# A change to a kernel

A Trainium2 kernel in Tile for eight cores. Each change is traced through the code before it is run; then its result is given, and at the end why.

## The inputs

From the reference program:

~~~python
kernel_name = 'mk_seq_postln_d1_jaxref_r8_0e9e3f'
~~~

The reference program's inputs, by name, type and shape, before any split over the cores:

~~~text
L0_attn_x: bfloat16 [4, 1024, 256]
L0_attn_Wq: bfloat16 [256, 2048]
L0_attn_Wk: bfloat16 [256, 512]
L0_attn_Wv: bfloat16 [256, 512]
L0_attn_Wo: bfloat16 [2048, 256]
L0_ffn_gate_w: bfloat16 [8, 256]
L0_ffn_w_up: bfloat16 [704, 256]
L0_ffn_w_gate: bfloat16 [704, 256]
L0_ffn_w_down: bfloat16 [256, 704]
L0_ffn_up_A: bfloat16 [8, 16, 256]
L0_ffn_up_B: bfloat16 [8, 704, 16]
L0_ffn_gate_A: bfloat16 [8, 16, 256]
L0_ffn_gate_B: bfloat16 [8, 704, 16]
L0_ffn_down_A: bfloat16 [8, 16, 704]
L0_ffn_down_B: bfloat16 [8, 256, 16]
~~~

## The kernel

This version passes the check below.

~~~python
from contextlib import ExitStack
import ml_dtypes
import numpy as np
import concourse.bass as bass
import concourse.tile as tile
from concourse import mybir
BF = mybir.dt.bfloat16
F32 = mybir.dt.float32
U32 = mybir.dt.uint32
H16 = mybir.dt.float16
ACT = mybir.ActivationFunctionType
ALU = mybir.AluOpType
AX = mybir.AxisListType
EN = mybir.EngineType
SCALE = 1.0 / float(np.sqrt(128.0))
NEG = -1e30
EPS = 1e-5
def input_shard_spec():
    return {"L0_attn_x": (("core_a", "core_b"), None, None)}
def _masks():
    r = np.arange(128)[:, None] % 64
    j = np.arange(64)[None, :]
    cur = np.where(j <= r, 0.0, NEG)
    prev = np.where(j > r, 0.0, NEG)
    none = np.full((128, 64), NEG)
    even = np.concatenate([cur, prev], 1)
    odd = np.concatenate([prev, cur], 1)
    first = np.concatenate([cur, none], 1)
    norm = np.concatenate([even, even, odd, odd], 1)
    firsts = np.concatenate([np.concatenate([first, first, odd, odd], 1), norm], 0)
    return norm.astype(ml_dtypes.bfloat16), firsts.astype(ml_dtypes.bfloat16)
def kernel(tc, ins, outs):
    nc = tc.nc
    x = ins["L0_attn_x"][0]
    Wq, Wk, Wv, Wo = (ins["L0_attn_" + n] for n in ("Wq", "Wk", "Wv", "Wo"))
    g = lambda n: ins["L0_ffn_" + n]
    out = outs[0][:, :, :].flatten_outer_dims()
    pid = nc.partition_id()
    par = pid % 2
    norm, firsts = _masks()
    c_mask = nc.inline_tensor(norm, name="c_mask")
    c_first = nc.inline_tensor(firsts, name="c_first")
    c_ident = nc.inline_tensor(np.eye(128).astype(ml_dtypes.bfloat16), name="c_ident")
    c_ident2 = nc.inline_tensor(np.tile(np.eye(64), (2, 2)).astype(ml_dtypes.bfloat16), name="c_ident2")
    c_identh = nc.inline_tensor(np.eye(128).astype(np.float16), name="c_identh")
    c_identf = nc.inline_tensor(np.eye(128).astype(np.float32), name="c_identf")
    c_iota = nc.inline_tensor(np.tile((np.arange(128) // 16)[None, :], (128, 1)).astype(np.float16), name="c_iota")
    osel = np.zeros((8, 2, 8), np.float32)
    for p in range(8):
        osel[p, :, p ^ 1] = 1.0
    c_osel = nc.inline_tensor(osel.reshape(16, 8), name="c_osel")
    groups = [list(range(8))]
    with ExitStack() as es:
        P1 = es.enter_context(tc.tile_pool(name="p1", bufs=1))
        W = es.enter_context(tc.tile_pool(name="work", bufs=2))
        W3 = es.enter_context(tc.tile_pool(name="work3", bufs=3))
        PB = es.enter_context(tc.tile_pool(name="psb", bufs=2, space=bass.MemoryType.PSUM))
        PS = es.enter_context(tc.tile_pool(name="pss", bufs=4, space=bass.MemoryType.PSUM))
        def big():
            return PB.tile([128, 1024], F32, name="big", tag="big")
        def small(dt=F32):
            return PS.tile([128, 512 if dt == F32 else 1024], dt, name="small" + str(dt)[-4:], tag="small")
        es.enter_context(tc.manual_schedule(engines={EN.PE, EN.Activation, EN.DVE, EN.Pool}))
        xs = P1.tile([128, 5, 256], BF, name="xs")
        ident = P1.tile([128, 128], BF, name="ident")
        ident2 = P1.tile([128, 128], BF, name="ident2")
        wk = P1.tile([128, 2, 512], BF, name="wk")
        wq = P1.tile([128, 2, 2048], BF, name="wq")
        wv = P1.tile([128, 2, 512], BF, name="wv")
        maskf = P1.tile([128, 512], BF, name="maskf")
        mask = P1.tile([128, 512], BF, name="mask")
        identh = P1.tile([128, 128], H16, name="identh")
        warm = P1.tile([128, 512], BF, name="warm")
        nc.vector.memset(warm[:], 0.0)
        tiny = P1.tile([128, 1], F32, name="tiny")
        nc.vector.memset(tiny[:], 0.0)
        Wr = lambda w: w.rearrange("(c p) n -> p c n", p=128)
        nc.sync.dma_start(out=xs[:, 0, :], in_=x[384:512, :])
        nc.scalar.dma_start(out=ident[:], in_=c_ident[:, :])
        nc.sync.dma_start(out=xs[:, 1:5, :], in_=x[bass.ds(par * 512, 512), :].rearrange("(t p) d -> p t d", p=128))
        nc.scalar.dma_start(out=wk[:], in_=Wr(Wk[:, :]))
        nc.scalar.dma_start(out=wq[:, :, 0:512], in_=Wr(Wq[:, 0:512]))
        nc.scalar.activation(out=tiny[:], in_=tiny[:], func=ACT.Exp)
        nc.sync.dma_start(out=maskf[:], in_=c_first[bass.ds(par * 128, 128), :])
        nc.sync.dma_start(out=ident2[:], in_=c_ident2[:, :])
        nc.sync.dma_start(out=wq[:, :, 512:1024], in_=Wr(Wq[:, 512:1024]))
        nc.sync.dma_start(out=wv[:], in_=Wr(Wv[:, :]))
        nc.sync.dma_start(out=mask[:], in_=c_mask[:, :])
        nc.sync.dma_start(out=wq[:, :, 1024:1536], in_=Wr(Wq[:, 1024:1536]))
        nc.sync.dma_start(out=identh[:], in_=c_identh[:, :])
        nc.sync.dma_start(out=wq[:, :, 1536:2048], in_=Wr(Wq[:, 1536:2048]))
        ubs = P1.tile([64, 8, 11, 16], BF, name="ubs")
        gbs = P1.tile([64, 8, 11, 16], BF, name="gbs")
        for t, n in ((ubs, "up_B"), (gbs, "gate_B")):
            nc.sync.dma_start(out=t[:].rearrange("p e l r -> p e (l r)"),
                              in_=g(n).rearrange("e (p l) r -> p e (l r)", l=11))
        dbs = P1.tile([64, 8, 4, 16], BF, name="dbs")
        nc.sync.dma_start(out=dbs[:].rearrange("p e l r -> p e (l r)"),
                          in_=g("down_B").rearrange("e (p l) r -> p e (l r)", l=4))
        wo = P1.tile([128, 16, 256], BF, name="wo")
        nc.sync.dma_start(out=wo[:], in_=Wo[:, :].rearrange("(h p) n -> p h n", p=128))
        gws = P1.tile([8, 256], BF, name="gws")
        nc.sync.dma_start(out=gws[:], in_=g("gate_w")[:, :])
        wds = P1.tile([128, 3, 64], BF, name="wds")
        nc.sync.dma_start(out=wds[:, 0:2, :], in_=g("w_down")[:, 640:704].rearrange("(c p) h -> p c h", p=128))
        nc.sync.dma_start(out=wds[:, 2, :], in_=g("down_A").rearrange("e r h -> (e r) h")[:, 640:704])
        identf = P1.tile([128, 128], F32, name="identf")
        nc.sync.dma_start(out=identf[:], in_=c_identf[:, :])
        iota = P1.tile([128, 128], H16, name="iota")
        nc.sync.dma_start(out=iota[:], in_=c_iota[:, :])
        oselt = P1.tile([2, 8], F32, name="oselt")
        nc.sync.dma_start(out=oselt[:], in_=c_osel[bass.ds(pid * 2, 2), :])
        mhalf = P1.tile([128, 4], F32, name="mhalf")
        nc.gpsimd.memset(mhalf[:], -0.5)
        eb9 = P1.tile([2, 1], F32, name="eb9")
        nc.gpsimd.memset(eb9[:], float(np.e))
        def evac(e, o, i):
            if e == "a":
                nc.scalar.copy(out=o, in_=i)
            else:
                nc.vector.tensor_copy(out=o, in_=i)
        mm = nc.tensor.matmul
        wps = big()
        for _ in range(8):
            mm(wps[:, 0:512], warm[:, 0:128], warm[:], start=True, stop=True, skip_group_check=True)
        xT = P1.tile([128, 2, 640], BF, name="xT")
        for c in range(2):
            ps = small(BF)
            for t in range(5):
                nc.tensor.transpose(ps[:, t * 128:(t + 1) * 128], xs[:, t, c * 128:(c + 1) * 128], ident[:])
            evac("av"[c], xT[:, c, :], ps[:, 0:640])
        kT = P1.tile([128, 4, 832], H16, name="kT")
        vA = P1.tile([128, 4, 512], H16, name="vA")
        vB = P1.tile([128, 4, 512], H16, name="vB")
        qT = P1.tile([128, 4, 8, 4, 64], H16, name="qT")
        def kproj(h):
            def f(e):
                ps = small()
                for c in range(2):
                    mm(ps[:], wk[:, c, h * 128:(h + 1) * 128], xT[:, c, 128:640], start=c == 0, stop=c == 1)
                pv = ps[:].rearrange("p (m a j) -> p m a j", m=4, a=2)
                evac("a", kT[:, h, 0:256].rearrange("p (m j) -> p m j", m=4), pv[:, :, 0, :])
                evac("v", kT[:, h, 320:576].rearrange("p (m j) -> p m j", m=4), pv[:, :, 1, :])
            return f
        def khalo(e):
            ps = small()
            for h in range(4):
                for c in range(2):
                    mm(ps[:, h * 64:(h + 1) * 64], wk[:, c, h * 128:(h + 1) * 128], xT[:, c, 64:128],
                       start=c == 0, stop=c == 1)
            evac(e, kT[:, :, 256:320], ps[:, 0:256].rearrange("p (h j) -> p h j", h=4))
        def kpair(h, n):
            if n % 2 == 0:
                o, st = (n // 2) * 64, 256
            else:
                o, st = ((n - 1) // 2) * 64, 320
            return kT[:, h, o:o + 2 * st].rearrange("p (a b) -> p a b", a=2)[:, :, 0:64]
        def vproj(m):
            def f(e):
                ps = small()
                for c in range(2):
                    mm(ps[:], xT[:, c, (m + 1) * 128:(m + 2) * 128], wv[:, c, :], start=c == 0, stop=c == 1)
                if m >= 0:
                    evac(e, vA[:, m, :], ps[:])
                    nc.gpsimd.tensor_copy(out=vB[0:64, m, :], in_=vA[0:64, m, :])
                    if m < 3:
                        nc.gpsimd.tensor_copy(out=vB[64:128, m + 1, :], in_=vA[64:128, m, :])
                else:
                    evac(e, vB[64:128, 0, :], ps[64:128, :])
            return f
        def qproj(h, r):
            def f(e):
                hq = h * 4 + r
                ps = small()
                for c in range(2):
                    mm(ps[:], wq[:, c, hq * 128:(hq + 1) * 128], xT[:, c, 128:640], start=c == 0, stop=c == 1)
                o, i = qT[:, h, :, r, :], ps[:].rearrange("p (n j) -> p n j", n=8)
                if e == "a":
                    nc.scalar.mul(out=o, in_=i, mul=SCALE)
                else:
                    nc.vector.tensor_scalar(out=o, in0=i, scalar1=SCALE, scalar2=None, op0=ALU.mult)
            return f
        wuT = P1.tile([128, 2, 704], BF, name="wuT")
        wgT = P1.tile([128, 2, 704], BF, name="wgT")
        wdT = P1.tile([128, 6, 256], BF, name="wdT")
        daT = P1.tile([128, 6, 128], BF, name="daT")
        ubT = P1.tile([128, 704], BF, name="ubT")
        gbT = P1.tile([128, 704], BF, name="gbT")
        dbT = P1.tile([128, 256], BF, name="dbT")
        aaT = P1.tile([128, 2, 2, 128], BF, name="aaT")
        gwT = P1.tile([128, 2, 8], BF, name="gwT")
        nc.sync.dma_start_transpose(out=wuT[:], in_=g("w_up")[:, :])
        nc.sync.dma_start_transpose(out=wgT[:], in_=g("w_gate")[:, :])
        for i, n in enumerate(("up_A", "gate_A")):
            nc.sync.dma_start_transpose(out=aaT[:, i, :, :], in_=g(n).rearrange("e r h -> (e r) h"))
        nc.sync.dma_start_transpose(out=wdT[:, 0:5, :], in_=g("w_down")[:, 0:640])
        nc.sync.dma_start_transpose(out=daT[:, 0:5, :], in_=g("down_A").rearrange("e r h -> (e r) h")[:, 0:640])
        def prep_d(e):
            ps = small(BF)
            for o in (0, 64):
                for c in range(3):
                    nc.tensor.transpose(ps[o:o + 64, c * 128:(c + 1) * 128], wds[:, c, :], ident[:])
            evac(e, wdT[:, 5, :], ps[:, 0:256])
            evac(e, daT[:, 5, :], ps[:, 256:384])
        srs = {}
        def prep_b0(s, d, L):
            sr = P1.tile([64, L, 8, 16], BF, name="sr" + d.name)
            nc.gpsimd.tensor_copy(out=sr[:].rearrange("p l e r -> p e l r"), in_=s[:])
            srs[d.name] = sr
        def prep_b(d, L):
            def f(e):
                sr = srs[d.name]
                ps = small(BF)
                for l in range(L):
                    nc.tensor.transpose(ps[:, l * 64:(l + 1) * 64], sr[:, l, :, :].rearrange("p e r -> p (e r)"), ident[0:64, 0:64])
                evac(e, d[:].rearrange("p (q l) -> p q l", l=L), ps[:, 0:L * 64].rearrange("p (l q) -> p q l", l=L))
            return f
        def prep_g(e):
            ps = small(BF)
            for c in range(2):
                nc.tensor.transpose(ps[:, c * 8:(c + 1) * 8], gws[:, c * 128:(c + 1) * 128], ident[0:8, 0:8])
            evac(e, gwT[:], ps[:, 0:16].rearrange("p (c e) -> p c e", c=2))
        aT = P1.tile([128, 16, 512], H16, name="aT")
        units = [(hf, h) for hf in range(2) for h in range(4)]
        St, Nm, Ex, Sm, Pn_, PT_, O_ = ({} for _ in range(7))
        def att_s(u):
            hf, h = units[u]
            S = St[u] = big()
            for b in range(2):
                mk = maskf if (hf == 0 and b == 0) else mask
                hb = slice(b * 64, (b + 1) * 64)
                mm(S[:, b * 512:(b + 1) * 512], ident2[hb, :], mk[hb, :], start=True, stop=True, skip_group_check=True)
            for t in range(8):
                n, rp = hf * 4 + t // 2, t % 2
                mm(S[:, t * 128:(t + 1) * 128].rearrange("p (a b) -> p a b", a=2),
                   qT[:, h, n, rp * 2:rp * 2 + 2, :].rearrange("p a b -> p (a b)"),
                   kpair(h, n), start=False, stop=True, skip_group_check=True)
        def att_r(u):
            nm = Nm[u] = W3.tile([128, 8], F32, name="nm")
            nc.vector.tensor_reduce(out=nm[:], in_=St[u][:].rearrange("p (t k) -> p t k", t=8), axis=AX.X, op=ALU.max, negate=True)
        def att_x(u, a, b):
            if a == 0:
                Ex[u] = W3.tile([128, 8, 128], H16, name="Pt")
                Sm[u] = W3.tile([128, 8], F32, name="sm")
            for t in range(a, b):
                nc.scalar.activation(out=Ex[u][:, t, :], in_=St[u][:, t * 128:(t + 1) * 128], func=ACT.Exp,
                                     bias=Nm[u][:, t:t + 1], scale=1.0, accum_out=Sm[u][:, t:t + 1])
        def att_n(u, split=8):
            rc = W3.tile([128, 8], F32, name="rc")
            Pn = Pn_[u] = W3.tile([128, 8, 128], H16, name="Pn")
            nc.vector.reciprocal(out=rc[:], in_=Sm[u][:])
            for eng, ts in ((nc.vector, slice(split, 8)), (nc.gpsimd, slice(0, split))):
                if ts.start == ts.stop:
                    continue
                w = ts.stop - ts.start
                eng.tensor_tensor(out=Pn[:, ts, :], in0=Ex[u][:, ts, :],
                                  in1=rc[:, ts].unsqueeze(2).to_broadcast([128, w, 128]), op=ALU.mult)
        def att_t(u):
            pp = small(H16)
            for t in range(8):
                nc.tensor.transpose(pp[:, t * 128:(t + 1) * 128], Pn_[u][:, t, :], identh[:])
            PT = PT_[u] = W3.tile([128, 4, 256], H16, name="PT")
            nc.vector.tensor_copy(out=PT[:].rearrange("p a b -> p (a b)"), in_=pp[:])
        def att_v(u, es_="av"):
            hf, h = units[u]
            for b in range(2):
                O = small()
                for i in range(2):
                    n = hf * 4 + b * 2 + i
                    v = vA[:, (n - 1) // 2, :] if n % 2 else vB[:, n // 2, :]
                    mm(O[:, i * 256:(i + 1) * 256], v[:, h * 128:(h + 1) * 128], PT_[u][:, b * 2 + i, :], start=True, stop=True)
                n0 = hf * 4 + b * 2
                evac(es_[b], aT[:, h * 4:(h + 1) * 4, n0 * 64:(n0 + 2) * 64].rearrange("p r (n j) -> p n r j", n=2),
                     O[:].rearrange("p (n r j) -> p n r j", n=2, r=4))
        yh = P1.tile([128, 4, 256], H16, name="yh")
        yT = P1.tile([128, 2, 512], H16, name="yT")
        mT = P1.tile([128, 2, 512], H16, name="mT")
        md = P1.tile([128, 512], H16, name="md")
        m8 = P1.tile([128, 4, 8], F32, name="m8")
        lmx = P1.tile([2, 2], F32, name="lmx")
        both = P1.tile([2, 2, 2], F32, name="both")
        ones2 = P1.tile([2, 128], F32, name="ones2")
        nc.vector.memset(ones2[:], 1.0)
        ones1 = P1.tile([128, 1], F32, name="ones1")
        nc.vector.memset(ones1[:], 1.0)
        eb8 = P1.tile([128, 8], F32, name="eb8")
        nc.gpsimd.memset(eb8[:], float(np.e))
        eP = P1.tile([128, 4, 2], F32, name="eP")
        z = P1.tile([128, 2, 2, 512], BF, name="z")
        st = {}
        def ln_s(tag, r):
            n = r.shape[1]
            bs = W.tile([128, n, 6], F32, name="bs" + tag)
            for t in range(n):
                nc.vector.bn_stats(out=bs[:, t, :], in_=r[:, t, :])
            return bs
        def ln_t(tag, bs):
            n = bs.shape[1]
            ag = W.tile([128, n, 2], F32, name="ag" + tag)
            for t in range(n):
                nc.vector.bn_aggr(out=ag[:, t, :], in_=bs[:, t, :])
            ve = W.tile([128, n], F32, name="ve" + tag)
            nc.vector.tensor_scalar(out=ve[:], in0=ag[:, :, 1], scalar1=EPS, scalar2=None, op0=ALU.add)
            rs = W.tile([128, n], F32, name="rs" + tag)
            nc.gpsimd.tensor_tensor(out=rs[:], in0=ve[:], in1=mhalf[:, 0:n], op=ALU.pow)
            return ag, rs
        def ln_b(r, ag, rs, o, t):
            nc.vector.tensor_scalar(out=o, in0=r[:, t, :], scalar1=ag[:, t, 0:1], scalar2=rs[:, t:t + 1],
                                    op0=ALU.subtract, op1=ALU.mult)
        def wo_p(p, a, b):
            if a == 0:
                st["wo", p] = small()
            ps = st["wo", p]
            for hq in range(a, b):
                for t in range(2):
                    ts = slice((p * 2 + t) * 128, (p * 2 + t + 1) * 128)
                    mm(ps[:, t * 256:(t + 1) * 256], aT[:, hq, ts], wo[:, hq, :], start=hq == 0 and t == 0, stop=hq == 15,
                       skip_group_check=True)
        def post_a(p):
            r = W.tile([128, 2, 256], F32, name="r1")
            nc.vector.tensor_tensor(out=r[:], in0=st["wo", p][:].rearrange("p (t d) -> p t d", t=2),
                                    in1=xs[:, p * 2 + 1:p * 2 + 3, :], op=ALU.add)
            st["ln", p] = r
        def post_a1(p):
            st["bs", p] = ln_s("1", st["ln", p])
        def post_a2(p):
            st["ln", p] = (st["ln", p], *ln_t("1", st["bs", p]))
        def post_b(p):
            for t in range(2):
                ln_b(*st["ln", p], yh[:, p * 2 + t, :], t)
        def post_c(p):
            ps = small(H16)
            for t in range(2):
                for c in range(2):
                    nc.tensor.transpose(ps[:, c * 256 + t * 128:c * 256 + (t + 1) * 128], yh[:, p * 2 + t, c * 128:(c + 1) * 128], identh[:])
            nc.scalar.copy(out=yT[:, :, p * 256:(p + 1) * 256], in_=ps[:, 0:512].rearrange("p (c j) -> p c j", c=2))
        def post_d(p):
            ps = small()
            for t in range(2):
                ts = slice((p * 2 + t) * 128, (p * 2 + t + 1) * 128)
                for c in range(2):
                    mm(ps[:, t * 8:(t + 1) * 8], yT[:, c, ts], gwT[:, c, :], start=c == 0, stop=c == 1)
            i8 = W.tile([128, 2, 8], U32, name="i8")
            lg = ps[:, 0:16].rearrange("p (t e) -> p t e", t=2)
            for t in range(2):
                nc.vector.max(out=m8[:, p * 2 + t, :], in_=lg[:, t, :])
            for t in range(2):
                nc.vector.max_index(out=i8[:, t, :], in_max=m8[:, p * 2 + t, :], in_values=lg[:, t, :])
            idf = W.tile([128, 2, 2], F32, name="idf")
            nc.vector.tensor_copy(out=idf[:], in_=i8[:, :, 0:2])
            oh = W.tile([128, 4, 128], H16, name="oh")
            for t in range(2):
                for k in range(2):
                    nc.vector.tensor_scalar(out=oh[:, k * 2 + t, :], in0=iota[:], scalar1=idf[:, t, k:k + 1], scalar2=2.0,
                                            op0=ALU.is_equal, op1=ALU.mult)
            st["oh", p] = oh
        def post_e(p):
            oh = st["oh", p]
            hs = slice(p * 256, (p + 1) * 256)
            ps = small(H16)
            for i in range(4):
                nc.tensor.transpose(ps[:, i * 128:(i + 1) * 128], oh[:, i, :], identh[:])
            pt = small()
            for t in range(2):
                nc.tensor.transpose(pt[0:2, t * 128:(t + 1) * 128], m8[:, p * 2 + t, 0:2], identf[:])
            nc.scalar.copy(out=mT[:, :, hs], in_=ps[:, 0:512].rearrange("p (k j) -> p k j", k=2))
            nc.vector.tensor_tensor(out=md[:, hs], in0=mT[:, 1, hs], in1=mT[:, 0, hs], op=ALU.subtract)
            st["pt", p] = pt
        def post_m(p):
            nc.vector.tensor_reduce(out=lmx[:, p:p + 1], in_=st["pt", p][0:2, 0:256], axis=AX.X, op=ALU.max)
        def post_z(p):
            hs = slice(p * 256, (p + 1) * 256)
            ps = small()
            for i in range(2):
                for c in range(2):
                    mm(ps[:, i * 256:(i + 1) * 256], aaT[:, i, c, :], yT[:, c, hs], start=c == 0, stop=c == 1)
            pv = ps[:].rearrange("p (i j) -> p i j", i=2)
            for k, m in enumerate((mT[:, 0, hs], md[:, hs])):
                nc.vector.tensor_tensor(out=z[:, :, k, hs], in0=pv, in1=m.unsqueeze(1).to_broadcast([128, 2, 256]), op=ALU.mult)
        hT = P1.tile([128, 2, 2, 5, 256], BF, name="hT")
        hl = P1.tile([128, 2, 256], BF, name="hl")
        cP = P1.tile([128, 4, 2], F32, name="cP")
        ug = {}
        def up0(p, g):
            hs = slice(p * 256, (p + 1) * 256)
            if g < 2:
                t = big()
                ug[p, g] = (t[:, 0:512], t[:, 512:1024])
            else:
                ug[p, g] = (small()[:, :], small()[:, :])
            pairs = ((ug[p, g][0], wuT, ubT), (ug[p, g][1], wgT, gbT))
            for o, wT, _ in pairs:
                for jj in range(2):
                    j = g * 2 + jj
                    oo = o[:, jj * 256:(jj + 1) * 256]
                    for c in range(2):
                        if j < 5:
                            mm(oo, wT[:, c, j * 128:(j + 1) * 128], yT[:, c, hs], start=c == 0 and jj == 0, stop=c == 1, skip_group_check=True)
                        else:
                            for k in range(2):
                                mm(oo[k * 64:(k + 1) * 64, :], wT[:, c, 640:704], yT[:, c, hs], start=False, stop=c == 1, skip_group_check=True)
        def up0z(p, g):
            hs = slice(p * 256, (p + 1) * 256)
            for i, bT in enumerate((ubT, gbT)):
                o = ug[p, g][i]
                for jj in range(2):
                    j = g * 2 + jj
                    oo = o[:, jj * 256:(jj + 1) * 256]
                    if j < 5:
                        mm(oo, bT[:, j * 128:(j + 1) * 128], z[:, i, 0, hs], start=False, stop=True, skip_group_check=True)
                    else:
                        for k in range(2):
                            mm(oo[k * 64:(k + 1) * 64, :], bT[:, 640:704], z[:, i, 0, hs], start=False, stop=True, skip_group_check=True)
                        mm(oo[64:128, :], bT[:, 640:704], z[:, i, 1, hs], start=False, stop=True, skip_group_check=True)
        def up1(p, g):
            hs = slice(p * 256, (p + 1) * 256)
            for i, bT in enumerate((ubT, gbT)):
                for jj in range(2 if g < 2 else 1):
                    j = g * 2 + jj
                    mm(ug[p, g][i][:, jj * 256:(jj + 1) * 256], bT[:, j * 128:(j + 1) * 128], z[:, i, 1, hs],
                       start=False, stop=True, skip_group_check=True)
        def act(p, g, k):
            u, gg = ug[p, g]
            n = 256 if (g == 2 and k == 1) else 512
            su = W3.tile([128, 512], BF, name="su")
            nc.scalar.activation(out=su[:, 0:n], in_=u[:, 0:n], func=ACT.Silu)
            if g < 2:
                nc.vector.tensor_tensor(out=hT[:, p, k, g * 2:g * 2 + 2, :].rearrange("p a b -> p (a b)"), in0=gg, in1=su[:], op=ALU.mult)
            else:
                nc.vector.tensor_tensor(out=hT[:, p, k, 4, :], in0=gg[:, 0:256], in1=su[:, 0:256], op=ALU.mult)
                if k == 0:
                    nc.vector.tensor_tensor(out=hl[:, p, :], in0=gg[:, 256:512], in1=su[:, 256:512], op=ALU.mult)
        zk = P1.tile([128, 2, 2, 256], BF, name="zk")
        def down_a(p):
            hs = slice(p * 256, (p + 1) * 256)
            da = [small() for _ in range(2)]
            for k in range(2):
                for j in range(5):
                    mm(da[k][:, 0:256], daT[:, j, :], hT[:, p, k, j, :], start=j == 0, stop=False)
            for k in range(2):
                mm(da[k][:, 0:256], daT[k * 64:(k + 1) * 64, 5, :], hl[k * 64:(k + 1) * 64, p, :], start=False, stop=True)
            for k in range(2):
                nc.vector.tensor_tensor(out=zk[:, p, k, :], in0=da[k][:, 0:256], in1=mT[:, k, hs], op=ALU.mult)
        def down_b(p, t):
            ps = st["dn", p, t] = [small() for _ in range(2)]
            ts = slice(t * 128, (t + 1) * 128)
            for k in range(2):
                for j in range(5):
                    mm(ps[k][:, 0:256], hT[:, p, k, j, ts], wdT[:, j, :], start=j == 0, stop=False)
            for k in range(2):
                mm(ps[k][:, 0:256], hl[k * 64:(k + 1) * 64, p, ts], wdT[k * 64:(k + 1) * 64, 5, :], start=False, stop=False)
            for k in range(2):
                mm(ps[k][:, 0:256], zk[:, p, k, ts], dbT[:], start=False, stop=True)
        def down_c(p, t):
            ps = st["dn", p, t]
            tt = p * 2 + t
            r = W.tile([128, 1, 256], F32, name="r2")
            nc.vector.scalar_tensor_tensor(out=r[:, 0, :], in0=ps[1][:, 0:256], scalar=cP[:, tt, 1:2], in1=yh[:, tt, :], op0=ALU.mult, op1=ALU.add)
            nc.vector.scalar_tensor_tensor(out=r[:, 0, :], in0=ps[0][:, 0:256], scalar=cP[:, tt, 0:1], in1=r[:, 0, :], op0=ALU.mult, op1=ALU.add)
            st["l2", p, t] = (r, *ln_t("2", ln_s("2", r)))
        kproj(0)("a")
        khalo("v")
        for r in range(4):
            qproj(0, r)("av"[r % 2])
        att_s(0)
        att_r(0)
        kproj(1)("a")
        att_x(0, 0, 2)
        qproj(1, 0)("v")
        qproj(1, 1)("a")
        att_x(0, 2, 5)
        qproj(1, 2)("v")
        qproj(1, 3)("v")
        fill = [vproj(-1), vproj(0), vproj(1), kproj(2)] + [qproj(2, r) for r in range(4)]
        fill += [vproj(2), vproj(3), kproj(3)] + [qproj(3, r) for r in range(4)]
        fill += [prep_g, prep_b(ubT, 11), prep_b(gbT, 11), prep_b(dbT, 4), prep_d]
        def nf(e):
            if fill:
                fill.pop(0)(e)
        for i in range(8):
            if i > 1:
                att_t(i - 2)
            if i < 7:
                att_s(i + 1)
            if i > 0:
                att_n(i - 1, {1: 2, 6: 6, 7: 4}.get(i, 8))
            if i < 7:
                att_r(i + 1)
            if i == 4:
                wo_p(0, 0, 8)
            if i == 5:
                wo_p(0, 8, 12)
            if i == 6:
                post_a(0)
                post_a1(0)
                post_a2(0)
            if i == 7:
                post_b(0)
                wo_p(1, 0, 4)
            att_x(i, 5 if i == 0 else 0, 8 if i == 0 else 3)
            if i < 2:
                nf("v")
                nf("a")
            if i > 0:
                att_x(i, 3, 6)
            if i > 1:
                att_v(i - 2, "aa" if i == 7 else "av")
            if i == 5:
                wo_p(0, 12, 16)
            if i == 7:
                post_c(0)
            if i > 0:
                att_x(i, 6, 8)
            if i < 2:
                nf("v")
                nf("a")
                nf("v")
                nf("a")
                nf("v")
                if i == 0:
                    nf("a")
            else:
                nf("v" if i % 2 else "a")
            if i == 2:
                prep_b0(ubs, ubT, 11)
            if i == 3:
                prep_b0(gbs, gbT, 11)
                prep_b0(dbs, dbT, 4)
            if i == 7:
                post_d(0)
        nc.scalar.activation(out=tiny[:], in_=tiny[:], func=ACT.Silu)
        att_t(6)
        att_n(7, 4)
        wo_p(1, 4, 8)
        post_e(0)
        att_v(6, "aa")
        while fill:
            nf("a")
        post_z(0)
        att_t(7)
        up0(0, 0)
        att_v(7, "av")
        wo_p(1, 8, 12)
        up0z(0, 0)
        wo_p(1, 12, 16)
        post_a(1)
        post_a1(1)
        act(0, 0, 0)
        post_a2(1)
        up0(0, 1)
        up0z(0, 1)
        act(0, 1, 0)
        post_b(1)
        up1(0, 0)
        act(0, 0, 1)
        post_c(1)
        up0(0, 2)
        post_d(1)
        up0z(0, 2)
        act(0, 2, 0)
        up1(0, 1)
        act(0, 1, 1)
        post_e(1)
        up1(0, 2)
        act(0, 2, 1)
        up0(1, 0)
        post_z(1)
        post_m(0)
        post_m(1)
        def bcast2(v, o):
            dg = W.tile([2, 2], F32, name="dg")
            nc.vector.tensor_scalar(out=dg[:], in0=identf[0:2, 0:2], scalar1=v, scalar2=None, op0=ALU.mult)
            mm(o, ones2[:], dg[:], start=True, stop=True)
        nc.vector.tensor_tensor(out=both[:, 0, 0:1], in0=lmx[:, 0:1], in1=lmx[:, 1:2], op=ALU.max)
        up0z(1, 0)
        ps = small()
        bcast2(both[:, 0, 0:1], ps[:, 0:2])
        act(1, 0, 0)
        dP = P1.tile([128, 4, 2], F32, name="dP")
        nc.vector.tensor_tensor(out=dP[:], in0=m8[:, :, 0:2], in1=ps[:, 0:2].unsqueeze(1).to_broadcast([128, 4, 2]), op=ALU.subtract)
        nc.gpsimd.tensor_tensor(out=eP[:].rearrange("p t k -> p (t k)"), in0=eb8[:], in1=dP[:].rearrange("p t k -> p (t k)"), op=ALU.pow)
        down_a(0)
        up0(1, 1)
        up0z(1, 1)
        ps = small()
        for t in range(4):
            mm(ps[0:2, 0:1], eP[:, t, :], ones1[:], start=t == 0, stop=t == 3)
        nc.vector.tensor_copy(out=both[:, 0, 1:2], in_=ps[0:2, 0:1])
        every = P1.tile([2, 8, 2], F32, name="every")
        with tc.collective(replica_groups=groups, shared_outs=[every[:]], sems=1) as cc:
            (recv,) = cc.sems
            cc.remote_dma_broadcast_einops(every[:], both[:, 0, :], remote_sem=recv, repeat="R p f -> S p R f")
            act(1, 1, 0)
            up1(1, 0)
            act(1, 0, 1)
            up0(1, 2)
            up0z(1, 2)
            act(1, 2, 0)
            up1(1, 1)
            act(1, 1, 1)
            cc.wait_inc(recv, 16, acquire=[every[:]])
        ot = P1.tile([2, 2, 8], F32, name="ot")
        nc.vector.tensor_tensor(out=ot[:], in0=every[:].rearrange("p r f -> p f r"), in1=oselt[:].unsqueeze(1).to_broadcast([2, 2, 8]), op=ALU.mult)
        nc.vector.tensor_reduce(out=both[:, 1, :], in_=ot[:], axis=AX.X, op=ALU.add)
        dm = P1.tile([2, 1], F32, name="dm")
        nc.vector.tensor_scalar(out=dm[:], in0=both[:, 1, 0:1], scalar1=both[:, 0, 0:1], scalar2=80.0, op0=ALU.subtract, op1=ALU.min)
        fe = P1.tile([2, 1], F32, name="fe")
        nc.gpsimd.tensor_tensor(out=fe[:], in0=eb9[:], in1=dm[:], op=ALU.pow)
        up1(1, 2)
        act(1, 2, 1)
        tot = P1.tile([2, 1], F32, name="tot")
        nc.vector.scalar_tensor_tensor(out=tot[:], in0=both[:, 1, 1:2], scalar=fe[:], in1=both[:, 0, 1:2], op0=ALU.mult, op1=ALU.add)
        cf = P1.tile([2, 1], F32, name="cf")
        nc.vector.reciprocal(out=cf[:], in_=tot[:])
        mine = [P1.tile([128, 256], BF, name="mine%d" % t) for t in range(4)]
        allo = [P1.tile([128, 8, 256], BF, name="allo%d" % t) for t in range(4)]
        with tc.collective(replica_groups=groups, shared_outs=[a[:] for a in allo], sems=4) as cc:
            def send(p, t):
                tt = p * 2 + t
                ln_b(*st["l2", p, t], mine[tt][:], 0)
                cc.remote_dma_broadcast_einops(allo[tt][:], mine[tt][:], remote_sem=cc.sems[tt], repeat="R p f -> S p R f")
            down_b(0, 0)
            ps = small()
            bcast2(cf[:], ps[:, 0:2])
            nc.vector.tensor_tensor(out=cP[:], in0=eP[:], in1=ps[:, 0:2].unsqueeze(1).to_broadcast([128, 4, 2]), op=ALU.mult)
            down_c(0, 0)
            down_b(0, 1)
            down_c(0, 1)
            send(0, 0)
            down_a(1)
            send(0, 1)
            down_b(1, 0)
            down_c(1, 0)
            down_b(1, 1)
            down_c(1, 1)
            send(1, 0)
            send(1, 1)
            for tt in range(4):
                cc.wait_inc(cc.sems[tt], 16, acquire=[allo[tt][:]])
                nc.sync.dma_start(out=out[:, :].rearrange("(r t p) d -> t p r d", r=8, t=4)[tt], in_=allo[tt][:])
~~~

## The check

Each version is built for the chip and then run in the instruction-level simulator with its race detector on. The run must end, and the outputs must be finite and agree with the reference within bounds. A version can fail by a data race, a semaphore race, a deadlock, NaN or inf, wrong values, a read of memory that it has not written, or a refusal by the build. The simulator fills memory that was never written with NaN and refuses most reads of bytes that still belong to an earlier tile. Tile gives a tile its slot at its first write; tiles of one tag take their slots in the order in which the code first writes them, while other ready work may be reordered; a deadlock over slots is found when the kernel is built.

## Change 1, to the kernel above

~~~diff
--- before.py
+++ after.py
@@ -249,29 +249,33 @@
             rc = W3.tile([128, 8], F32, name="rc")
             Pn = Pn_[u] = W3.tile([128, 8, 128], H16, name="Pn")
             nc.vector.reciprocal(out=rc[:], in_=Sm[u][:])
-            for eng, ts in ((nc.vector, slice(split, 8)), (nc.gpsimd, slice(0, split))):
-                if ts.start == ts.stop:
-                    continue
+            for eng, ts in ((nc.gpsimd, slice(8 - split, 8)), (nc.vector, slice(0, 8 - split))):
                 w = ts.stop - ts.start
-                eng.tensor_tensor(out=Pn[:, ts, :], in0=Ex[u][:, ts, :],
-                                  in1=rc[:, ts].unsqueeze(2).to_broadcast([128, w, 128]), op=ALU.mult)
+                if w:
+                    eng.tensor_tensor(out=Pn[:, ts, :], in0=Ex[u][:, ts, :],
+                                      in1=rc[:, ts].unsqueeze(2).to_broadcast([128, w, 128]), op=ALU.mult)
         def att_t(u):
-            pp = small(H16)
+            pp = PT_[u] = small(H16)
             for t in range(8):
                 nc.tensor.transpose(pp[:, t * 128:(t + 1) * 128], Pn_[u][:, t, :], identh[:])
+        def att_e(u):
+            pp = PT_[u]
             PT = PT_[u] = W3.tile([128, 4, 256], H16, name="PT")
             nc.vector.tensor_copy(out=PT[:].rearrange("p a b -> p (a b)"), in_=pp[:])
-        def att_v(u, es_="av"):
+        def att_v(u):
             hf, h = units[u]
+            O_[u] = [small() for _ in range(2)]
             for b in range(2):
-                O = small()
                 for i in range(2):
                     n = hf * 4 + b * 2 + i
                     v = vA[:, (n - 1) // 2, :] if n % 2 else vB[:, n // 2, :]
-                    mm(O[:, i * 256:(i + 1) * 256], v[:, h * 128:(h + 1) * 128], PT_[u][:, b * 2 + i, :], start=True, stop=True)
+                    mm(O_[u][b][:, i * 256:(i + 1) * 256], v[:, h * 128:(h + 1) * 128], PT_[u][:, b * 2 + i, :], start=True, stop=True)
+        def att_g(u, es_="av"):
+            hf, h = units[u]
+            for b in range(2):
                 n0 = hf * 4 + b * 2
                 evac(es_[b], aT[:, h * 4:(h + 1) * 4, n0 * 64:(n0 + 2) * 64].rearrange("p r (n j) -> p n r j", n=2),
-                     O[:].rearrange("p (n r j) -> p n r j", n=2, r=4))
+                     O_[u][b][:].rearrange("p (n r j) -> p n r j", n=2, r=4))
         yh = P1.tile([128, 4, 256], H16, name="yh")
         yT = P1.tile([128, 2, 512], H16, name="yT")
         mT = P1.tile([128, 2, 512], H16, name="mT")
@@ -334,12 +338,14 @@
                 for c in range(2):
                     nc.tensor.transpose(ps[:, c * 256 + t * 128:c * 256 + (t + 1) * 128], yh[:, p * 2 + t, c * 128:(c + 1) * 128], identh[:])
             nc.scalar.copy(out=yT[:, :, p * 256:(p + 1) * 256], in_=ps[:, 0:512].rearrange("p (c j) -> p c j", c=2))
-        def post_d(p):
-            ps = small()
+        def post_d0(p):
+            ps = st["lg", p] = small()
             for t in range(2):
                 ts = slice((p * 2 + t) * 128, (p * 2 + t + 1) * 128)
                 for c in range(2):
                     mm(ps[:, t * 8:(t + 1) * 8], yT[:, c, ts], gwT[:, c, :], start=c == 0, stop=c == 1)
+        def post_d(p):
+            ps = st["lg", p]
             i8 = W.tile([128, 2, 8], U32, name="i8")
             lg = ps[:, 0:16].rearrange("p (t e) -> p t e", t=2)
             for t in range(2):
@@ -368,28 +374,31 @@
             st["pt", p] = pt
         def post_m(p):
             nc.vector.tensor_reduce(out=lmx[:, p:p + 1], in_=st["pt", p][0:2, 0:256], axis=AX.X, op=ALU.max)
-        def post_z(p):
+        def post_z0(p):
             hs = slice(p * 256, (p + 1) * 256)
-            ps = small()
+            ps = st["z", p] = small()
             for i in range(2):
                 for c in range(2):
                     mm(ps[:, i * 256:(i + 1) * 256], aaT[:, i, c, :], yT[:, c, hs], start=c == 0, stop=c == 1)
-            pv = ps[:].rearrange("p (i j) -> p i j", i=2)
+        def post_z(p):
+            hs = slice(p * 256, (p + 1) * 256)
+            pv = st["z", p][:].rearrange("p (i j) -> p i j", i=2)
             for k, m in enumerate((mT[:, 0, hs], md[:, hs])):
                 nc.vector.tensor_tensor(out=z[:, :, k, hs], in0=pv, in1=m.unsqueeze(1).to_broadcast([128, 2, 256]), op=ALU.mult)
         hT = P1.tile([128, 2, 2, 5, 256], BF, name="hT")
         hl = P1.tile([128, 2, 256], BF, name="hl")
         cP = P1.tile([128, 4, 2], F32, name="cP")
         ug = {}
-        def up0(p, g):
+        def up0(p, g, part=(0, 1)):
             hs = slice(p * 256, (p + 1) * 256)
-            if g < 2:
-                t = big()
-                ug[p, g] = (t[:, 0:512], t[:, 512:1024])
-            else:
-                ug[p, g] = (small()[:, :], small()[:, :])
-            pairs = ((ug[p, g][0], wuT, ubT), (ug[p, g][1], wgT, gbT))
-            for o, wT, _ in pairs:
+            if 0 in part:
+                if g < 2:
+                    t = big()
+                    ug[p, g] = (t[:, 0:512], t[:, 512:1024])
+                else:
+                    ug[p, g] = (small()[:, :], small()[:, :])
+            for i in part:
+                o, wT = ug[p, g][i], (wuT, wgT)[i]
                 for jj in range(2):
                     j = g * 2 + jj
                     oo = o[:, jj * 256:(jj + 1) * 256]
@@ -480,37 +489,39 @@
         for i in range(8):
             if i > 1:
                 att_t(i - 2)
+            if i > 0:
+                att_n(i - 1, {1: 2, 6: 4}.get(i, 8))
+            if i > 1:
+                att_e(i - 2)
             if i < 7:
                 att_s(i + 1)
+                att_r(i + 1)
+            att_x(i, 5 if i == 0 else 0, 8 if i == 0 else 3)
+            if i < 2:
+                nf("v")
+                nf("a")
+            if i == 6:
+                post_a(0)
+                post_a1(0)
+            if i == 7:
+                post_a2(0)
             if i > 0:
-                att_n(i - 1, {1: 2, 6: 6, 7: 4}.get(i, 8))
-            if i < 7:
-                att_r(i + 1)
+                att_x(i, 3, 8)
+            if i > 1:
+                att_v(i - 2)
+            if i == 7:
+                post_b(0)
+                post_c(0)
+            if i > 1:
+                att_g(i - 2, "aa" if i > 5 else "av")
             if i == 4:
                 wo_p(0, 0, 8)
             if i == 5:
                 wo_p(0, 8, 12)
-            if i == 6:
-                post_a(0)
-                post_a1(0)
-                post_a2(0)
-            if i == 7:
-                post_b(0)
-                wo_p(1, 0, 4)
-            att_x(i, 5 if i == 0 else 0, 8 if i == 0 else 3)
-            if i < 2:
-                nf("v")
-                nf("a")
-            if i > 0:
-                att_x(i, 3, 6)
-            if i > 1:
-                att_v(i - 2, "aa" if i == 7 else "av")
-            if i == 5:
                 wo_p(0, 12, 16)
             if i == 7:
-                post_c(0)
-            if i > 0:
-                att_x(i, 6, 8)
+                wo_p(1, 0, 4)
+                post_d0(0)
             if i < 2:
                 nf("v")
                 nf("a")
@@ -520,66 +531,71 @@
                 if i == 0:
                     nf("a")
             else:
-                nf("v" if i % 2 else "a")
+                nf("v")
             if i == 2:
                 prep_b0(ubs, ubT, 11)
             if i == 3:
                 prep_b0(gbs, gbT, 11)
                 prep_b0(dbs, dbT, 4)
-            if i == 7:
-                post_d(0)
-        nc.scalar.activation(out=tiny[:], in_=tiny[:], func=ACT.Silu)
         att_t(6)
         att_n(7, 4)
+        att_e(6)
+        nc.scalar.activation(out=tiny[:], in_=tiny[:], func=ACT.Silu)
+        post_d(0)
+        post_z0(0)
         wo_p(1, 4, 8)
+        att_v(6)
+        att_g(6, "aa")
+        att_t(7)
+        att_e(7)
         post_e(0)
-        att_v(6, "aa")
-        while fill:
-            nf("a")
+        up0(0, 0, (0,))
+        att_v(7)
+        att_g(7, "aa")
         post_z(0)
-        att_t(7)
-        up0(0, 0)
-        att_v(7, "av")
         wo_p(1, 8, 12)
+        up0(0, 0, (1,))
         up0z(0, 0)
         wo_p(1, 12, 16)
         post_a(1)
         post_a1(1)
+        post_a2(1)
         act(0, 0, 0)
-        post_a2(1)
         up0(0, 1)
         up0z(0, 1)
+        post_b(1)
+        post_c(1)
         act(0, 1, 0)
-        post_b(1)
         up1(0, 0)
+        up0(0, 2, (0,))
+        post_d0(1)
+        post_d(1)
         act(0, 0, 1)
-        post_c(1)
-        up0(0, 2)
-        post_d(1)
+        up0(0, 2, (1,))
+        post_z0(1)
+        up1(0, 1)
+        post_e(1)
+        act(0, 1, 1)
         up0z(0, 2)
+        post_z(1)
         act(0, 2, 0)
-        up1(0, 1)
-        act(0, 1, 1)
-        post_e(1)
+        post_m(0)
+        post_m(1)
+        up0(1, 0)
         up1(0, 2)
         act(0, 2, 1)
-        up0(1, 0)
-        post_z(1)
-        post_m(0)
-        post_m(1)
         def bcast2(v, o):
             dg = W.tile([2, 2], F32, name="dg")
             nc.vector.tensor_scalar(out=dg[:], in0=identf[0:2, 0:2], scalar1=v, scalar2=None, op0=ALU.mult)
             mm(o, ones2[:], dg[:], start=True, stop=True)
         nc.vector.tensor_tensor(out=both[:, 0, 0:1], in0=lmx[:, 0:1], in1=lmx[:, 1:2], op=ALU.max)
-        up0z(1, 0)
         ps = small()
         bcast2(both[:, 0, 0:1], ps[:, 0:2])
-        act(1, 0, 0)
+        up0z(1, 0)
         dP = P1.tile([128, 4, 2], F32, name="dP")
         nc.vector.tensor_tensor(out=dP[:], in0=m8[:, :, 0:2], in1=ps[:, 0:2].unsqueeze(1).to_broadcast([128, 4, 2]), op=ALU.subtract)
         nc.gpsimd.tensor_tensor(out=eP[:].rearrange("p t k -> p (t k)"), in0=eb8[:], in1=dP[:].rearrange("p t k -> p (t k)"), op=ALU.pow)
-        down_a(0)
+        act(1, 0, 0)
         up0(1, 1)
         up0z(1, 1)
         ps = small()
@@ -591,6 +607,7 @@
             (recv,) = cc.sems
             cc.remote_dma_broadcast_einops(every[:], both[:, 0, :], remote_sem=recv, repeat="R p f -> S p R f")
             act(1, 1, 0)
+            down_a(0)
             up1(1, 0)
             act(1, 0, 1)
             up0(1, 2)
~~~

### Trace

1. The hunks, in the diff's order.
   - `att_n`: the Pool and DVE split over `Pn` slices changes sides.
   - `att_t`/`att_e` and `att_v`/`att_g`: PE writes and evacuations are separated. Tag "small" is touched, and both O tiles now exist together.
   - `post_d` becomes `post_d0` (PE, tile `lg`) plus `post_d`; `post_z` becomes `post_z0` (PE, tile `z`) plus `post_z`. Both tiles are "small".
   - `up0` takes `part`: banks of `ug` are filled in one or two calls.
   - Main loop: `att_n`, `att_e`, `post_*` and `wo_p` are reordered, and `nf` always gets "v".
   - Tail: new order, `while fill` removed.
   - `down_a(0)` moves into the first collective.

2. `att_n`. With split 2 (i=1), Pool takes tiles 6..7 and DVE 0..5. With 8, Pool takes 0..7 and DVE has w=0, which `if w:` skips. With 4, the halves are 4..7 and 0..3. All eight tiles of `Pn` are written before `att_t` reads them. Pool touches only SBUF (`Ex`, `rc`, `Pn`).

3. `att_t`/`att_e`/`att_v`. `PT_[u]` holds the PSUM tile first and is overwritten by the SBUF tile in `att_e`. Is `att_v` ever reached while it still holds the PSUM tile? Iteration i runs `att_t(i-2)`, `att_e(i-2)`, `att_v(i-2)`; the tail runs `att_t(6)`, `att_e(6)`, `att_v(6)` and the same for 7. Every matmul therefore gets the SBUF tile. `O_` is one of the seven dicts already created.

4. Does removing `while fill` lose work? `fill` has 8 + 7 + 5 = 20 entries. The calls are 8 at i=0 (2+5+1), 7 at i=1 and one each for i=2..7, which makes 21. `prep_d` runs at i=6, and `srs` for ubT (end of i=2) and gbT/dbT (end of i=3) precede their `prep_b` at i=3, 4, 5. Nothing is lost.

5. `wo_p` against `att_g`. `wo_p(0,12,16)` at i=5 reads head group 3 of half 0, written by `att_g(3)` just above it. `wo_p(1,4,8)` reads unit 5, evacuated at i=7; `wo_p(1,12,16)` reads unit 7, after `att_g(7)`. The readers follow their writers.

6. Slots of "big" (2). `att_s(i+1)` needs the slot of `St[i-1]`, whose last reader `att_x(i-1)` stands in the previous iteration on Act. That wait ends.

7. Slots of "small": `bufs=4`, one 2 KiB bank each. PE, Activation, DVE and Pool are under `manual_schedule`, so each engine keeps code order. Different engines still advance separately, so a fifth tile is harmless if some held tile's last access can run without the stalled engine.
   - i=4..6: `wo` of p=0 plus at most two O tiles makes 3.
   - i=7: two O tiles and the tile of `post_c(0)` make 3; then `wo1` and `lg0`, 2.
   - Tail: `wo1`, `lg0`, `pp6` make 3. After `att_e(6)` and `post_d(0)`, `wo1` and `z0` remain; `att_v(6)` brings 4.

8. `post_e(0)` takes its `ps` (released by the Act copy) and `pt0`. Held then: `wo1`, `z0`, `pt0`. `att_v(7)` writes O0 (4) and O1 (a fifth). Does that hang? PE stalls on O1, but O0's two matmuls are already issued ahead of it, and Act's `att_g(7)` copies O0 first. That copy needs nothing from O1, so O0's slot returns. DVE's `post_z(0)` can return `z0` too. This place makes progress.

9. Next stretch. `post_z(0)` releases `z0` and `post_a(1)` releases `wo1`. Only `pt0` remains: its sole reader is `post_m(0)`, which now stands after `act(0, 2, 0)`. Then in PE order:
   - `post_c(1)`: taken and returned by Act.
   - `up0(0, 2, (0,))` writes ugA: held pt0, ugA.
   - `post_d0(1)`: `lg1`, returned by DVE in `post_d(1)`.
   - `up0(0, 2, (1,))` writes ugB: held pt0, ugA, ugB.
   - `post_z0(1)` writes `st["z", 1]`: held pt0, ugA, ugB, z1. All four slots are taken.
   - `up1(0, 1)`: "big" only.
   - `post_e(1)`: `ps = small(H16)` and its first transpose needs a fifth slot.

10. Can any of the four be released while PE waits there?
    - ugA and ugB: first read by `act(0, 2, 0)`, and they are written again by `up0z(0, 2)` and `up1(0, 2)`. These matmuls stand behind `post_e(1)` on PE, so neither tile can finish.
    - z1: read by DVE in `post_z(1)`. DVE's earlier entry is `md[:, hs]` in `post_e(1)`, which reads `mT[:, 1, hs]`. That comes from `nc.scalar.copy(out=mT[:, :, hs], in_=ps[:, 0:512]...)`, which reads the very `ps` that PE cannot write. DVE stops at `md`, before `post_z(1)`.
    - pt0: read by DVE in `post_m(0)`, further behind the same `md`.
    
    Act also stops at that copy. Pool has no access to PSUM. PE waits for DVE, DVE for Act, Act for PE.

11. Could the old order have the same cycle? There, `post_e(1)` met pt0, ugA and ugB only: three held, `ps` took the fourth, and `pt` waited for the Act copy of `ps`, which could run. The old `post_z(1)` wrote its tile after `post_e(1)`, following `act(0, 2, 1)`. The early `post_z0(1)` is the added holder, so the difference is accounted for.

12. Remaining places. `up0` by parts keeps `start` on the first matmul of each bank (jj=0, c=0). The j=5 matmuls run with `start=False` after it, on bits which that start cleared; the Trainium skill's PSUM page states that such a write overwrites where the bit is clear. `down_a(0)` inside the collective uses local tiles and follows `act(0,2,1)`, which writes `hl` and `hT`.

13. Weighing. The slot cycle at `post_e(1)` does not depend on timing: all four holders are written earlier on PE, and each release is behind the stalled instruction through ordered engines. No earlier fault stands out. Slot allocation happens at build, so the expected outcome is that the build reports a deadlock over tag "small".

Verdict before the run: it deadlocks (chance of passing: 4 in 100).

### Result

The version deadlocked.

~~~text
concourse.bass_interp.DeadlockException: Deadlock detected!
Tile smallat16_994 (needed by I-995, InstMatmult from kernel.py::368) is waiting for a slot of tag 'small' of pool 'pss' (bufs=4); all of that tag's slots are held by smallat32_864, smallat32_951, smallat32_952, smallat32_985.
If the tiles on a line above must be live at the same time, raise bufs= for their tag or give some of them another tag.
Core 0, ins I-996, InstMatmult from kernel.py::368 deadlocked waiting for instruction I-995, InstMatmult from kernel.py::368 to start in instruction I-996
Core 0, ins I-997, InstMatmult from kernel.py::368 deadlocked waiting for instruction I-996, InstMatmult from kernel.py::368 to start in instruction I-997
Core 0, ins I-1000, InstMatmult from kernel.py::371 deadlocked waiting for instruction I-995, InstMatmult from kernel.py::368 to start in instruction I-1000
Core 0, ins I-1000, InstMatmult from kernel.py::371 deadlocked waiting for instruction I-998, InstMatmult from kernel.py::368 to start in instruction I-1000
Core 0, ins I-1001, InstMatmult from kernel.py::371 deadlocked waiting for instruction I-1000, InstMatmult from kernel.py::371 to start in instruction I-1001
Core 0, ins I-1001, InstMatmult from kernel.py::371 deadlocked waiting for instruction I-995, InstMatmult from kernels/ti
~~~

## Trying a fix

Steps 9 and 10 found it: `smallat16_994` is `ps` of `post_e(1)`; holders 864, 951, 952, 985 are pt0, ugA, ugB, z1. A repair can free one before I-995. `post_m(0)` needs only pt0, so it can follow `post_e(0)`, keeping the early `post_z0(1)`.

~~~diff
--- before.py
+++ after.py
@@ -550,4 +550,5 @@
         att_e(7)
         post_e(0)
+        post_m(0)
         up0(0, 0, (0,))
         att_v(7)
@@ -580,5 +581,4 @@
         post_z(1)
         act(0, 2, 0)
-        post_m(0)
         post_m(1)
         up0(1, 0)
~~~

At `post_e(1)` ugA, ugB and z1 hold three slots. `ps` takes the fourth, the Act copy returns it, and pt1 follows. `post_z(1)` and `post_m(1)` free two before the next small tile. In the first collective `da` and the new `ug` pair make four at most. The early `post_m(0)` writes only column 0 of `lmx`. The remaining risk is a fault behind the first one in the reordered tail, which no run has reached. Chance of passing: 90 in 100.

The patched version passed the check.

The run confirms that with the first `pt` freed early, the build finds a slot for every tile and the outputs pass; it was not run on a chip. The patch cures the fault for the check. It keeps the early `post_z0(1)` and gives up only the late place of `post_m(0)`: DVE now runs that reduction ahead of `post_z(0)`. By the code, the second `pt` still takes the fourth slot, so none is spare there.

## Why change 1 failed

The rule: a tile needs a free slot of its tag, as the message shows, and a slot returns only after its holder's last access. Under `tc.manual_schedule` a stalled first write holds back everything behind it on PE. The kernel before the change wrote the second z tile after `post_e(1)` and `act(0, 2, 1)`, so only three slots were held when `post_e(1)` wrote `ps`.

On a chip. The build stops while the instructions are being ordered, so no program exists and nothing reaches a chip.

The trace in hindsight. The forecast was right. Steps 9 and 10 decided it, and step 11 correctly named `post_z0(1)` as the added holder. Recounted: 20 entries of `fill` against 21 calls, and the fifth tile at `att_v(7)` that still makes progress; both stand. Three details of the trace are wrong, and none bears on the verdict. In step 1, `nf` always gets "v" only from i=2 on; for i below 2 the calls still alternate "v" and "a". In step 7, the count for i=4..6 leaves out the tile that `nf` writes, a possible fourth, which still fits the four slots. In step 12, `act(0, 2, 1)` writes only `hT`; `hl` is written by `act(0, 2, 0)` under `if k == 0:`, and `down_a(0)` follows both. The failing version stopped at build, so its values were never checked. The patched version carries the lines of steps 2 to 5 and 12 unchanged, and it passed.

To carry over. When a change writes a tile earlier, or moves a tile's last access later, in a manually ordered kernel, count the tiles of its tag still held at each later first write, and follow each holder's last access to see whether its engine waits on the stalled write.
